# Reordering the weight splits against the PSUM copies, with private part buffers for one-group tables, stores moved to the scalar queue, and a shorter tail for the last table and the fallback flag

A Trainium2 kernel in raw Bass, reviewed for correctness before it was run.

## The reference

~~~python
import numpy as np
import jax
import jax.numpy as jnp
def _softmax(x, axis=-1):
    return jax.nn.softmax(x, axis=axis)
def _gelu(x):
    return jax.nn.gelu(x, approximate=True)
def _silu(x):
    return jax.nn.silu(x)
def _sigmoid(x):
    return jax.nn.sigmoid(x)
def _layernorm(x, axis=-1, eps=1e-05):
    m = jnp.mean(x, axis=axis, keepdims=True)
    v = jnp.var(x, axis=axis, keepdims=True)
    return (x - m) / jnp.sqrt(v + eps)
def _scatter_add(tgt, idx, src, axis=0):
    return tgt.at[idx].add(src)
def _segment_sum(src, seg, n):
    return jax.ops.segment_sum(src, seg, n)
kernel_name = 'mk_rec_standalone_d1_rec_r8_ec5f32'
def setup_inputs(seed: int=0):
    np.random.seed(seed)
    _w = jnp.asarray
    def _rec_inputs():
        import jax
        import jax.numpy as jnp
        _rk = jax.random.key(seed)
        r_x0 = jax.random.bernoulli(jax.random.fold_in(_rk, 1), 1e-05, (1024, 12500)).astype(jnp.float32)
        r_x1 = jax.random.bernoulli(jax.random.fold_in(_rk, 2), 2e-05, (1024, 6250)).astype(jnp.float32)
        r_x2 = jax.random.bernoulli(jax.random.fold_in(_rk, 3), 5e-05, (1024, 2500)).astype(jnp.float32)
        r_x3 = jax.random.bernoulli(jax.random.fold_in(_rk, 4), 0.0001, (1024, 1250)).astype(jnp.float32)
        r_x4 = jax.random.bernoulli(jax.random.fold_in(_rk, 5), 0.0002, (1024, 625)).astype(jnp.float32)
        r_x5 = jax.random.bernoulli(jax.random.fold_in(_rk, 6), 0.0005, (1024, 250)).astype(jnp.float32)
        r_x6 = jax.random.bernoulli(jax.random.fold_in(_rk, 7), 0.001, (1024, 1000)).astype(jnp.float32)
        r_x7 = jax.random.bernoulli(jax.random.fold_in(_rk, 8), 0.002, (1024, 500)).astype(jnp.float32)
        r_x8 = jax.random.bernoulli(jax.random.fold_in(_rk, 9), 0.005, (1024, 200)).astype(jnp.float32)
        r_x9 = jax.random.bernoulli(jax.random.fold_in(_rk, 10), 0.01, (1024, 100)).astype(jnp.float32)
        return (r_x0, r_x1, r_x2, r_x3, r_x4, r_x5, r_x6, r_x7, r_x8, r_x9)
    r_x0, r_x1, r_x2, r_x3, r_x4, r_x5, r_x6, r_x7, r_x8, r_x9 = _rec_inputs()
    def _L0_rec_setup():
        import jax, jax.numpy as jnp
        import numpy as np
        VOCABS = [12500, 6250, 2500, 1250, 625, 250, 1000, 500, 200, 100]
        BATCH = 1024
        EMB_DIM = 64
        key = jax.random.key(seed)
        inp = {}
        for i, v in enumerate(VOCABS):
            key, k_idx, k_w = jax.random.split(key, 3)
            idx = jax.random.randint(k_idx, (BATCH,), 0, v)
            inp[f'x{i}'] = jax.nn.one_hot(idx, v, dtype=jnp.float32)
            inp[f'w{i}'] = jax.random.normal(k_w, (v, EMB_DIM), dtype=jnp.float32) * 0.05
        return inp
    _L0_rec_all = _L0_rec_setup()
    _L0_rec_in = {k: v for k, v in _L0_rec_all.items() if k in ('w0', 'w1', 'w2', 'w3', 'w4', 'w5', 'w6', 'w7', 'w8', 'w9')}
    del _L0_rec_all
    return {'r_x0': r_x0, 'r_x1': r_x1, 'r_x2': r_x2, 'r_x3': r_x3, 'r_x4': r_x4, 'r_x5': r_x5, 'r_x6': r_x6, 'r_x7': r_x7, 'r_x8': r_x8, 'r_x9': r_x9, 'L0_rec_w0': _L0_rec_in['w0'], 'L0_rec_w1': _L0_rec_in['w1'], 'L0_rec_w2': _L0_rec_in['w2'], 'L0_rec_w3': _L0_rec_in['w3'], 'L0_rec_w4': _L0_rec_in['w4'], 'L0_rec_w5': _L0_rec_in['w5'], 'L0_rec_w6': _L0_rec_in['w6'], 'L0_rec_w7': _L0_rec_in['w7'], 'L0_rec_w8': _L0_rec_in['w8'], 'L0_rec_w9': _L0_rec_in['w9']}
def reference(r_x0, r_x1, r_x2, r_x3, r_x4, r_x5, r_x6, r_x7, r_x8, r_x9, L0_rec_w0, L0_rec_w1, L0_rec_w2, L0_rec_w3, L0_rec_w4, L0_rec_w5, L0_rec_w6, L0_rec_w7, L0_rec_w8, L0_rec_w9):
    import jax
    import jax.numpy as jnp
    def _L0_rec_ref(x0, x1, x2, x3, x4, x5, x6, x7, x8, x9, w0, w1, w2, w3, w4, w5, w6, w7, w8, w9):
        import jax, jax.numpy as jnp
        import numpy as np
        VOCABS = [12500, 6250, 2500, 1250, 625, 250, 1000, 500, 200, 100]
        BATCH = 1024
        EMB_DIM = 64
        xs = [x0, x1, x2, x3, x4, x5, x6, x7, x8, x9]
        ws = [w0, w1, w2, w3, w4, w5, w6, w7, w8, w9]
        embs = [jnp.dot(x, w) for x, w in zip(xs, ws)]
        emb_sum = embs[0]
        q_emb = jnp.dot(xs[0] ** 2, ws[0] ** 2)
        for i in range(1, len(xs)):
            emb_sum = emb_sum + embs[i]
            q_emb = q_emb + jnp.dot(xs[i] ** 2, ws[i] ** 2)
        fm_ans = 0.5 * (emb_sum ** 2 - q_emb)
        return jnp.concatenate([fm_ans] + embs, axis=-1)
    y = _L0_rec_ref(r_x0, r_x1, r_x2, r_x3, r_x4, r_x5, r_x6, r_x7, r_x8, r_x9, L0_rec_w0, L0_rec_w1, L0_rec_w2, L0_rec_w3, L0_rec_w4, L0_rec_w5, L0_rec_w6, L0_rec_w7, L0_rec_w8, L0_rec_w9)
    return y
_drawn_inputs = setup_inputs
def setup_inputs(seed=0):
    import zlib
    import numpy as np
    out = dict(_drawn_inputs(seed))
    spreads = {}
    factors = {}
    for name, (base, spread) in spreads.items():
        noise = np.random.default_rng([zlib.crc32(name.encode()), seed]).standard_normal(out[name].shape)
        drawn = base * np.exp(spread * noise) if base else spread * noise
        out[name] = jnp.asarray(drawn.astype(out[name].dtype))
    for name, factor in factors.items():
        out[name] = (out[name] * factor).astype(out[name].dtype)
    return out
~~~

## The kernel before

This version passed the check below.

~~~python
from contextlib import ExitStack
import concourse.bass as bass
from concourse import mybir
ALU = mybir.AluOpType
ACT = mybir.ActivationFunctionType
F32 = mybir.dt.float32
BF16 = mybir.dt.bfloat16
I32 = mybir.dt.int32
P = 128
D = 64
BATCH = 1024
NB = BATCH // P
PARTS = 6
PD = PARTS * D
VOCABS = [12500, 6250, 2500, 1250, 625, 250, 1000, 500, 200, 100]
NT = len(VOCABS)
TILES = [-(-v // P) for v in VOCABS]
ORDER = [
    (8, [[1, 1]]),
    (6, [[4, 4]]),
    (7, [[2, 2]]),
    (0, [[4, 3]] * 14),
    (4, [[3, 2]]),
    (1, [[4, 3]] * 7),
    (9, [[1]]),
    (2, [[2, 2]] * 5),
    (5, [[2]]),
    (3, [[4, 2], [3, 1]]),
]
SLOTS = 4
CHUNK = 4
GROUP = 8
NGROUPS = sum(len(groups) for _, groups in ORDER)
NCHUNKS = sum(len(g) for _, groups in ORDER for g in groups)
class Group:
    def __init__(self, table, index, chunk, tile, sizes):
        self.table, self.index, self.chunk, self.tile, self.sizes = table, index, chunk, tile, sizes
        self.tiles = sum(sizes)
        self.last = False
def plan():
    tables, index, chunk = [], 0, 0
    for table, sizes in ORDER:
        groups, tile = [], 0
        for s in sizes:
            groups.append(Group(table, index, chunk, tile, s))
            index, chunk, tile = index + 1, chunk + len(s), tile + sum(s)
        assert tile == TILES[table]
        groups[-1].last = True
        pairs = (len(groups) - 2) // 2
        looped = pairs > 1 and all(len(s) * 2 == SLOTS and s == sizes[0] for s in sizes)
        n = 2 * pairs if looped else 0
        tables.append((table, groups[0], groups[1:3] if looped else [], pairs if looped else 0,
                       groups[1 + n:], groups[-1]))
    return tables
def groups_in_order():
    index = chunk = 0
    for table, sizes in ORDER:
        for s in sizes:
            yield Group(table, index, chunk, 0, s)
            index, chunk = index + 1, chunk + len(s)
def rec_kernel(nc, xs, ws, out):
    tables = plan()
    chunks_before = [g.chunk for g in groups_in_order()]
    w_first = {}
    total = 0
    for t, _ in ORDER:
        w_first[t] = total
        total += TILES[t]
    x_dram = [x.rearrange("(p t) b -> p (t b)", p=P) for x in xs]
    w_dram = [w.rearrange("(p t) d -> p (t d)", p=P) for w in ws]
    with ExitStack() as ctx:
        def sb(name, shape, dt):
            return ctx.enter_context(nc.sbuf_tensor(name, shape, dt))
        def sem(name):
            return ctx.enter_context(nc.semaphore(name))
        sums = ctx.enter_context(nc.psum_tensor("sums", [P, NB, 512], F32))
        w_all = sb("w_all", [P, total * D], F32)
        x_ring = [sb(f"x_ring{s}", [P, CHUNK * BATCH], F32) for s in range(SLOTS)]
        parts = [sb(f"parts{i}", [P, GROUP, PD], BF16) for i in range(2)]
        w_now = sb("w_now", [P, GROUP, D], F32)
        w_rest = sb("w_rest", [P, GROUP, D], F32)
        w_square = sb("w_square", [P, GROUP, D], F32)
        q_rest = sb("q_rest", [P, GROUP, D], F32)
        differs = [sb(f"differs{i}", [P, CHUNK * BATCH], BF16) for i in range(2)]
        odd_counts = sb("odd_counts", [P, NCHUNKS], F32)
        odd_total = sb("odd_total", [P, 1], F32)
        odd_flag = sb("odd_flag", [1, 1], I32)
        ones = sb("ones", [P, 1], F32)
        zeros = sb("zeros", [P, P], BF16)
        stage = sb("stage", [P, NB, PD], F32)
        low_sum = sb("low_sum", [P, NB, D], F32)
        emb_sum = sb("emb_sum", [P, NB, D], F32)
        q_sum = sb("q_sum", [P, NB, 3 * D], F32)
        out_sb = sb("out_sb", [P, NT + 1, NB, D], F32)
        w_landed = [sem(f"w_landed{t}") for t in range(NT)]
        x_landed = [sem(f"x_landed{s}") for s in range(SLOTS)]
        x_multiplied = sem("x_multiplied")
        x_checked = sem("x_checked")
        w_copied = sem("w_copied")
        w_high = sem("w_high")
        w_middle = sem("w_middle")
        w_rested = sem("w_rested")
        squared = sem("squared")
        q_high = sem("q_high")
        q_middle = sem("q_middle")
        q_rested = sem("q_rested")
        w_low = sem("w_low")
        parts_ready = sem("parts_ready")
        constants = sem("constants")
        bank_summed = sem("bank_summed")
        even_copied = sem("even_copied")
        odd_copied = sem("odd_copied")
        combined = sem("combined")
        table_out = sem("table_out")
        stage_used = sem("stage_used")
        odd_ready = sem("odd_ready")
        odd_summed = sem("odd_summed")
        flag_ready = sem("flag_ready")
        stored = sem("stored")
        gx_landed = sem("gx_landed")
        gx_ready = sem("gx_ready")
        g_multiplied = sem("g_multiplied")
        g_added = sem("g_added")
        g_chain = sem("g_chain")
        g_done = sem("g_done")
        block = ctx.enter_context(nc.Block())
        def run(eng, table, step, between=None):
            _, head, pair, pairs, rest, _ = table
            step(head, 0, head.chunk, head.index)
            if between:
                between()
            if pairs:
                with eng.Fori(0, pairs) as i:
                    for group in pair:
                        step(group, i, group.chunk + SLOTS * i, group.index + 2 * i)
            for group in rest:
                step(group, 0, group.chunk, group.index)
        def wait_whole(eng, n, b):
            if b < NB - 1:
                eng.wait_ge(bank_summed, (NB - 1) * n + b + 1)
            else:
                last = tables[n][5]
                eng.wait_ge(x_multiplied, last.chunk + len(last.sizes))
        def w_tiles(group, i):
            at = (w_first[group.table] + group.tile + 2 * group.tiles * i) * D
            return w_all[:, bass.ds(at, group.tiles * D)].rearrange("p (t d) -> p t d", d=D)
        @block.sync
        def _(sp):
            def load(group, i, k, g):
                at = group.tile + 2 * group.tiles * i
                for c, n in enumerate(group.sizes):
                    slot = (group.chunk + c) % SLOTS
                    if group.chunk + c >= SLOTS:
                        sp.wait_ge(x_multiplied, k + (c + 1 - SLOTS))
                        sp.wait_ge(x_checked, k + (c + 1 - SLOTS))
                    sp.dma_start(x_ring[slot][:, 0:n * BATCH],
                                 x_dram[group.table][:, bass.ds(at * BATCH, n * BATCH)]
                                 ).then_inc(x_landed[slot], 16)
                    at = at + n
            for table in tables:
                run(sp, table, load)
            for n, (t, _) in enumerate(ORDER):
                sp.wait_ge(table_out, n + 1)
                sp.dma_start(out[t + 1], out_sb[:, t + 1, :, :]).then_inc(stored, 16)
            sp.wait_ge(table_out, NT + 1)
            sp.dma_start(out[0], out_sb[:, 0, :, :]).then_inc(stored, 16)
            sp.wait_ge(stored, 16 * (NT + 1))
            sp.wait_ge(flag_ready, 1)
            odd = sp.value_load(odd_flag[0:1, 0:1], min_val=0, max_val=1)
            with sp.If(odd != 0):
                for n, (t, _) in enumerate(ORDER):
                    base = w_first[t]
                    with sp.Fori(0, TILES[t]) as i:
                        sp.wait_ge(g_multiplied, base + i + 1)
                        sp.dma_start(x_ring[0][:, 0:BATCH],
                                     x_dram[t][:, bass.ds(i * BATCH, BATCH)]).then_inc(gx_landed, 16)
                sp.wait_ge(g_done, 1)
                for t in range(NT + 1):
                    sp.dma_start(out[t], out_sb[:, t, :, :]).then_inc(stored, 16)
                sp.wait_ge(stored, 2 * 16 * (NT + 1))
        @block.scalar
        def _(act):
            for t, _ in ORDER:
                act.dma_start(w_all[:, w_first[t] * D:(w_first[t] + TILES[t]) * D],
                              w_dram[t]).then_inc(w_landed[t], 16)
            def split(group, i, k, g):
                part = parts[group.index % 2][:, 0:group.tiles, :]
                if group.index >= 2:
                    act.wait_ge(x_multiplied, k - (group.chunk - chunks_before[group.index - 1]))
                act.wait_ge(w_copied, g + 1)
                nc.scalar.activation(part[:, :, 0:D], w_now[:, 0:group.tiles, :], ACT.Copy).then_inc(w_high, 1)
                act.wait_ge(squared, g + 1)
                nc.scalar.activation(part[:, :, 3 * D:4 * D], w_square[:, 0:group.tiles, :],
                                     ACT.Copy).then_inc(q_high, 1)
                act.wait_ge(w_rested, g + 1)
                nc.scalar.activation(part[:, :, D:2 * D], w_rest[:, 0:group.tiles, :],
                                     ACT.Copy).then_inc(w_middle, 1)
                act.wait_ge(q_rested, g + 1)
                nc.scalar.activation(part[:, :, 4 * D:5 * D], q_rest[:, 0:group.tiles, :],
                                     ACT.Copy).then_inc(q_middle, 1)
            def to_stage(n):
                if n:
                    act.wait_ge(stage_used, n)
                for b in range(0, NB, 2):
                    wait_whole(act, n, b)
                    nc.scalar.activation(stage[:, b, :], sums[:, b, 0:PD], ACT.Copy
                                         ).then_inc(even_copied, 1)
            for n, table in enumerate(tables):
                run(act, table, split, (lambda m=n - 1: to_stage(m)) if n else None)
            to_stage(NT - 1)
        @block.gpsimd
        def _(pool):
            def split(group, i, k, g):
                part = parts[group.index % 2][:, 0:group.tiles, :]
                w = w_now[:, 0:group.tiles, :]
                rest, square = w_rest[:, 0:group.tiles, :], w_square[:, 0:group.tiles, :]
                qrest = q_rest[:, 0:group.tiles, :]
                if group.index:
                    pool.wait_ge(parts_ready, g)
                pool.wait_ge(w_landed[group.table], 16)
                nc.gpsimd.tensor_copy(w, w_tiles(group, i)).then_inc(w_copied, 1)
                pool.wait_ge(w_copied, g + 1)
                nc.gpsimd.tensor_tensor(square, w, w, ALU.mult).then_inc(squared, 1)
                pool.wait_ge(w_high, g + 1)
                nc.gpsimd.tensor_tensor(rest, w, part[:, :, 0:D], ALU.subtract).then_inc(w_rested, 1)
                pool.wait_ge(q_high, g + 1)
                nc.gpsimd.tensor_tensor(qrest, square, part[:, :, 3 * D:4 * D], ALU.subtract
                                        ).then_inc(q_rested, 1)
                pool.wait_ge(w_middle, g + 1)
                nc.gpsimd.tensor_tensor(part[:, :, 2 * D:3 * D], rest, part[:, :, D:2 * D],
                                        ALU.subtract).then_inc(w_low, 1)
                pool.wait_ge(q_middle, g + 1)
                nc.gpsimd.tensor_tensor(part[:, :, 5 * D:6 * D], qrest, part[:, :, 4 * D:5 * D],
                                        ALU.subtract).then_inc(parts_ready, 1)
            for table in tables:
                run(pool, table, split)
        @block.tensor
        def _(pe):
            def multiply(group, i, k, g):
                part = parts[group.index % 2]
                pe.wait_ge(w_low, g + 1)
                pe.wait_ge(parts_ready, g + 1)
                tile = 0
                for c, n in enumerate(group.sizes):
                    slot = (group.chunk + c) % SLOTS
                    pe.wait_ge(x_landed[slot], 16 * ((group.chunk + c) // SLOTS + 1 + i))
                    x = x_ring[slot][:, :].bitcast(BF16).rearrange("p (t b h) -> p t b h", h=2, b=BATCH)
                    for t in range(n):
                        tile += 1
                        whole = group.last and tile == group.tiles
                        for b in range(NB):
                            last = nc.tensor.matmul(sums[:, b, 0:PD], x[:, t, b * P:(b + 1) * P, 1],
                                                    part[:, tile - 1, :], start=False, stop=False,
                                                    skip_group_check=True)
                            if whole and b < NB - 1:
                                last.then_inc(bank_summed, 1)
                    last.then_inc(x_multiplied, 1)
            pe.wait_ge(constants, 1)
            for n, table in enumerate(tables):
                for b in range(NB):
                    if n:
                        pe.wait_ge(odd_copied if b % 2 else even_copied,
                                   NB // 2 * (n - 1) + b // 2 + 1)
                    nc.tensor.matmul(sums[:, b, PD:PD + 1], zeros[:, :], zeros[:, 0:1],
                                     start=True, stop=True, skip_group_check=True)
                run(pe, table, multiply)
            pe.wait_ge(constants, 2)
            pe.wait_ge(even_copied, NB // 2 * NT)
            pe.wait_ge(odd_ready, 1)
            nc.tensor.matmul(sums[0:1, 0, PD:PD + 1], odd_total[:, :], ones[:, :], start=True,
                             stop=True, skip_group_check=True).then_inc(odd_summed, 1)
            pe.wait_ge(flag_ready, 1)
            odd = pe.value_load(odd_flag[0:1, 0:1], min_val=0, max_val=1)
            with pe.If(odd != 0):
                w_tile, wq_tile = w_rest[:, 0, :], w_square[:, 0, :]
                for t, _ in ORDER:
                    base = w_first[t]
                    with pe.Fori(0, TILES[t]) as i:
                        pe.wait_ge(gx_landed, 16 * (base + i + 1))
                        pe.wait_ge(gx_ready, base + i + 1)
                        for b in range(NB):
                            nc.tensor.matmul(sums[:, b, 0:D], x_ring[0][:, b * P:(b + 1) * P],
                                             w_tile, start=True, stop=True, skip_group_check=True)
                            last = nc.tensor.matmul(sums[:, b, D:2 * D], x_ring[1][:, b * P:(b + 1) * P],
                                                    wq_tile, start=False, stop=True,
                                                    skip_group_check=True)
                        last.then_inc(g_multiplied, 1)
        @block.vector
        def _(dve):
            nc.vector.memset(zeros[:, :], 0.0).then_inc(constants, 1)
            nc.vector.memset(ones[:, :], 1.0).then_inc(constants, 1)
            nc.vector.memset(emb_sum[:, :, :], 0.0).then_inc(constants, 1)
            nc.vector.memset(q_sum[:, :, :], 0.0).then_inc(constants, 1)
            def check(group, i, k, g):
                for c, n in enumerate(group.sizes):
                    slot = (group.chunk + c) % SLOTS
                    dve.wait_ge(x_landed[slot], 16 * ((group.chunk + c) // SLOTS + 1 + i))
                    if group.chunk + c >= 2:
                        dve.wait_ge(x_checked, k + c - 1)
                    x = x_ring[slot][:, 0:n * BATCH]
                    nc.vector.scalar_tensor_tensor(out=differs[(group.chunk + c) % 2][:, 0:n * BATCH], in0=x, scalar=0.0,
                                                   in1=x, op0=ALU.is_gt, op1=ALU.not_equal,
                                                   accum_out=odd_counts[:, bass.ds(k + c, 1)]
                                                   ).then_inc(x_checked, 1)
            chain = [0]
            def link(ins, done):
                ins.then_inc(done, 1)
                chain[0] += 1
                dve.wait_ge(done, chain[0])
            def to_stage(n):
                for b in range(1, NB, 2):
                    wait_whole(dve, n, b)
                    nc.vector.tensor_copy(stage[:, b, :], sums[:, b, 0:PD]).then_inc(odd_copied, 1)
            def combine(n):
                t = ORDER[n][0]
                emb = out_sb[:, t + 1, :, :]
                if n == 0:
                    dve.wait_ge(constants, 4)
                dve.wait_ge(even_copied, NB // 2 * (n + 1))
                dve.wait_ge(odd_copied, NB // 2 * (n + 1))
                link(nc.vector.tensor_tensor(low_sum[:, :, :], stage[:, :, D:2 * D],
                                             stage[:, :, 2 * D:3 * D], ALU.add), combined)
                link(nc.vector.tensor_tensor(emb, low_sum[:, :, :], stage[:, :, 0:D], ALU.add), combined)
                link(nc.vector.tensor_tensor(q_sum[:, :, :], q_sum[:, :, :], stage[:, :, 3 * D:6 * D],
                                             ALU.add), combined)
                nc.vector.tensor_tensor(emb_sum[:, :, :], emb_sum[:, :, :], emb, ALU.add
                                        ).then_inc(stage_used, 1)
                dve.wait_ge(stage_used, n + 1)
                nc.vector.nop().then_inc(table_out, 1)
            for n, table in enumerate(tables):
                run(dve, table, check, (lambda m=n - 1: combine(m)) if n else None)
                to_stage(n)
            dve.wait_ge(x_checked, NCHUNKS)
            nc.vector.tensor_reduce(odd_total[:, :], odd_counts[:, :], mybir.AxisListType.X,
                                    ALU.add).then_inc(odd_ready, 1)
            combine(NT - 1)
            fm = out_sb[:, 0, :, :]
            link(nc.vector.tensor_tensor(low_sum[:, :, :], q_sum[:, :, D:2 * D],
                                         q_sum[:, :, 2 * D:3 * D], ALU.add), combined)
            link(nc.vector.tensor_tensor(low_sum[:, :, :], low_sum[:, :, :], q_sum[:, :, 0:D],
                                         ALU.add), combined)
            link(nc.vector.tensor_tensor(fm, emb_sum[:, :, :], emb_sum[:, :, :], ALU.mult), combined)
            link(nc.vector.tensor_tensor(fm, fm, low_sum[:, :, :], ALU.subtract), combined)
            nc.vector.tensor_scalar(fm, fm, 0.5, None, ALU.mult).then_inc(table_out, 1)
            dve.wait_ge(odd_summed, 1)
            nc.vector.tensor_scalar(odd_flag[0:1, 0:1], sums[0:1, 0, PD:PD + 1], 1.0, None,
                                    ALU.min).then_inc(flag_ready, 1)
            dve.wait_ge(flag_ready, 1)
            odd = dve.value_load(odd_flag[0:1, 0:1], min_val=0, max_val=1)
            with dve.If(odd != 0):
                steps = [0]
                def g_link(ins):
                    ins.then_inc(g_chain, 1)
                    steps[0] += 1
                    dve.wait_ge(g_chain, steps[0])
                q = q_sum[:, :, 0:D]
                dve.wait_ge(stored, 16 * (NT + 1))
                dve.wait_ge(x_multiplied, NCHUNKS)
                dve.wait_ge(parts_ready, NGROUPS)
                nc.vector.nop().then_inc(g_multiplied, 1)
                g_link(nc.vector.memset(q_sum[:, :, :], 0.0))
                g_link(nc.vector.memset(emb_sum[:, :, :], 0.0))
                for t, _ in ORDER:
                    base = w_first[t]
                    emb = out_sb[:, t + 1, :, :]
                    g_link(nc.vector.memset(emb, 0.0))
                    with dve.Fori(0, TILES[t]) as i:
                        dve.wait_ge(gx_landed, 16 * (base + i + 1))
                        w = w_all[:, bass.ds((base + i) * D, D)]
                        nc.vector.tensor_tensor(x_ring[1][:, 0:BATCH], x_ring[0][:, 0:BATCH],
                                                x_ring[0][:, 0:BATCH], ALU.mult)
                        nc.vector.tensor_tensor(w_square[:, 0, :], w, w, ALU.mult)
                        nc.vector.tensor_copy(w_rest[:, 0, :], w).then_inc(gx_ready, 1)
                        dve.wait_ge(g_multiplied, base + i + 2)
                        nc.vector.tensor_tensor(emb, emb, sums[:, :, 0:D], ALU.add)
                        nc.vector.tensor_tensor(q, q, sums[:, :, D:2 * D], ALU.add).then_inc(g_added, 1)
                        dve.wait_ge(g_added, base + i + 1)
                    g_link(nc.vector.tensor_tensor(emb_sum[:, :, :], emb_sum[:, :, :], emb, ALU.add))
                g_link(nc.vector.tensor_tensor(fm, emb_sum[:, :, :], emb_sum[:, :, :], ALU.mult))
                g_link(nc.vector.tensor_tensor(fm, fm, q, ALU.subtract))
                nc.vector.tensor_scalar(fm, fm, 0.5, None, ALU.mult).then_inc(g_done, 1)
def kernel(**inputs):
    import numpy as _np
    import concourse.bacc as _bacc
    from concourse.bass_utils import run_bass_kernel_spmd as _run
    nc = _bacc.Bacc("TRN2", target_bir_lowering=False, num_devices=1)
    arrays, xs, ws = {}, [], []
    for i, tiles in enumerate(TILES):
        x, w = _np.asarray(inputs[f"r_x{i}"]), _np.asarray(inputs[f"L0_rec_w{i}"])
        pad = ((0, tiles * P - VOCABS[i]), (0, 0))
        for name, a, aps in ((f"in_x{i}_dram", x.T, xs), (f"in_w{i}_dram", w, ws)):
            a = _np.ascontiguousarray(_np.pad(a, pad))
            arrays[name] = a
            aps.append(nc.dram_tensor(name, a.shape, F32, kind="ExternalInput").ap())
    out = nc.dram_tensor("out_0_dram", (NT + 1, P, NB, D), F32, kind="ExternalOutput").ap()
    rec_kernel(nc, xs, ws, out)
    r = _run(nc, [arrays], core_ids=[0])
    got = r.results[0]["out_0_dram"]
    return _np.ascontiguousarray(got.transpose(2, 1, 0, 3).reshape(BATCH, (NT + 1) * D))
~~~

## The change

The change lets the scalar and GpSimd engines split weights of coming tables before the copy-out of an earlier table blocks them, following an explicit `STEPS` list. Tables with a single group get their own part buffer, and the others share two buffers guarded by `free_after`. Finished tables are stored from the scalar queue during the run. The last table is reduced straight from PSUM, half by half, with its square sums shared between VectorE and GpSimd, and the odd-input flag moves to ScalarE.

~~~diff
--- before.py
+++ after.py
@@ -26,42 +26,64 @@
     (2, [[2, 2]] * 5),
     (5, [[2]]),
     (3, [[4, 2], [3, 1]]),
 ]
+STEPS = [
+    ("load", 8), ("load", 6), ("load", 7), ("load", 0), ("load", 4),
+    ("head", 8), ("head", 6), ("stage", 8), ("head", 7), ("stage", 6), ("head", 0), ("stage", 7),
+    ("load", 1), ("load", 9), ("head", 4), ("rest", 0), ("head", 1), ("stage", 0), ("stage", 4),
+    ("load", 2), ("load", 5), ("head", 9), ("rest", 1), ("head", 2), ("stage", 1), ("stage", 9),
+    ("load", 3), ("head", 5), ("rest", 2), ("head", 3), ("stage", 2), ("stage", 5), ("rest", 3),
+]
 SLOTS = 4
 CHUNK = 4
 GROUP = 8
 NGROUPS = sum(len(groups) for _, groups in ORDER)
 NCHUNKS = sum(len(g) for _, groups in ORDER for g in groups)
 class Group:
-    def __init__(self, table, index, chunk, tile, sizes):
-        self.table, self.index, self.chunk, self.tile, self.sizes = table, index, chunk, tile, sizes
+    def __init__(self, table, chunk, tile, sizes):
+        self.table, self.chunk, self.tile, self.sizes = table, chunk, tile, sizes
         self.tiles = sum(sizes)
         self.last = False
+        self.split = self.buffer = self.free_after = None
+class Table:
+    def __init__(self, table, sizes, chunk):
+        self.table, self.groups, tile = table, [], 0
+        for s in sizes:
+            self.groups.append(Group(table, chunk, tile, s))
+            chunk, tile = chunk + len(s), tile + sum(s)
+        assert tile == TILES[table]
+        self.groups[-1].last = True
+        self.end = chunk
+        pairs = (len(sizes) - 2) // 2
+        self.pairs = pairs if pairs > 1 else 0
+        if self.pairs:
+            assert all(2 * len(s) == SLOTS and s == sizes[0] for s in sizes)
+        self.looped = self.groups[1:3] if self.pairs else []
+        self.straight = self.groups[1 + 2 * self.pairs:]
 def plan():
-    tables, index, chunk = [], 0, 0
-    for table, sizes in ORDER:
-        groups, tile = [], 0
-        for s in sizes:
-            groups.append(Group(table, index, chunk, tile, s))
-            index, chunk, tile = index + 1, chunk + len(s), tile + sum(s)
-        assert tile == TILES[table]
-        groups[-1].last = True
-        pairs = (len(groups) - 2) // 2
-        looped = pairs > 1 and all(len(s) * 2 == SLOTS and s == sizes[0] for s in sizes)
-        n = 2 * pairs if looped else 0
-        tables.append((table, groups[0], groups[1:3] if looped else [], pairs if looped else 0,
-                       groups[1 + n:], groups[-1]))
+    tables, chunk = {}, 0
+    for t, sizes in ORDER:
+        tables[t] = Table(t, sizes, chunk)
+        chunk = tables[t].end
+    split, shared = 0, []
+    for step, t in STEPS:
+        if step not in ("head", "rest"):
+            continue
+        for group in tables[t].groups[:1] if step == "head" else tables[t].groups[1:]:
+            group.split, split = split, split + 1
+            if len(tables[t].groups) == 1:
+                group.buffer = f"parts_of_{t}"
+                continue
+            group.buffer = f"parts{len(shared) % 2}"
+            if group in tables[t].looped:
+                group.free_after = group.chunk - len(group.sizes)
+            elif len(shared) >= 2:
+                group.free_after = shared[-2].chunk + len(shared[-2].sizes)
+            shared.append(group)
     return tables
-def groups_in_order():
-    index = chunk = 0
-    for table, sizes in ORDER:
-        for s in sizes:
-            yield Group(table, index, chunk, 0, s)
-            index, chunk = index + 1, chunk + len(s)
 def rec_kernel(nc, xs, ws, out):
     tables = plan()
-    chunks_before = [g.chunk for g in groups_in_order()]
     w_first = {}
     total = 0
     for t, _ in ORDER:
         w_first[t] = total
@@ -75,14 +97,18 @@
             return ctx.enter_context(nc.semaphore(name))
         sums = ctx.enter_context(nc.psum_tensor("sums", [P, NB, 512], F32))
         w_all = sb("w_all", [P, total * D], F32)
         x_ring = [sb(f"x_ring{s}", [P, CHUNK * BATCH], F32) for s in range(SLOTS)]
-        parts = [sb(f"parts{i}", [P, GROUP, PD], BF16) for i in range(2)]
+        parts = {f"parts{i}": sb(f"parts{i}", [P, GROUP - 1, PD], BF16) for i in range(2)}
+        for t, table in tables.items():
+            if len(table.groups) == 1:
+                name = table.groups[0].buffer
+                parts[name] = sb(name, [P, TILES[t], PD], BF16)
         w_now = sb("w_now", [P, GROUP, D], F32)
         w_rest = sb("w_rest", [P, GROUP, D], F32)
         w_square = sb("w_square", [P, GROUP, D], F32)
         q_rest = sb("q_rest", [P, GROUP, D], F32)
-        differs = [sb(f"differs{i}", [P, CHUNK * BATCH], BF16) for i in range(2)]
+        differs = [sb(f"differs{i}", [P, CHUNK * BATCH], mybir.dt.uint8) for i in range(2)]
         odd_counts = sb("odd_counts", [P, NCHUNKS], F32)
         odd_total = sb("odd_total", [P, 1], F32)
         odd_flag = sb("odd_flag", [1, 1], I32)
         ones = sb("ones", [P, 1], F32)
@@ -90,8 +116,10 @@
         stage = sb("stage", [P, NB, PD], F32)
         low_sum = sb("low_sum", [P, NB, D], F32)
         emb_sum = sb("emb_sum", [P, NB, D], F32)
         q_sum = sb("q_sum", [P, NB, 3 * D], F32)
+        q_total = sb("q_total", [P, NB, D], F32)
+        q_last = sb("q_last", [P, NB, D], F32)
         out_sb = sb("out_sb", [P, NT + 1, NB, D], F32)
         w_landed = [sem(f"w_landed{t}") for t in range(NT)]
         x_landed = [sem(f"x_landed{s}") for s in range(SLOTS)]
         x_multiplied = sem("x_multiplied")
@@ -110,9 +138,13 @@
         bank_summed = sem("bank_summed")
         even_copied = sem("even_copied")
         odd_copied = sem("odd_copied")
         combined = sem("combined")
-        table_out = sem("table_out")
+        fm_ready = sem("fm_ready")
+        last_emb = sem("last_emb")
+        last_q_copied = sem("last_q_copied")
+        last_q_summed = sem("last_q_summed")
+        q_chain = sem("q_chain")
         stage_used = sem("stage_used")
         odd_ready = sem("odd_ready")
         odd_summed = sem("odd_summed")
         flag_ready = sem("flag_ready")
@@ -123,25 +155,23 @@
         g_added = sem("g_added")
         g_chain = sem("g_chain")
         g_done = sem("g_done")
         block = ctx.enter_context(nc.Block())
-        def run(eng, table, step, between=None):
-            _, head, pair, pairs, rest, _ = table
-            step(head, 0, head.chunk, head.index)
-            if between:
-                between()
-            if pairs:
-                with eng.Fori(0, pairs) as i:
-                    for group in pair:
-                        step(group, i, group.chunk + SLOTS * i, group.index + 2 * i)
-            for group in rest:
-                step(group, 0, group.chunk, group.index)
+        def run_head(eng, table, step):
+            group = table.groups[0]
+            step(group, 0, group.chunk, group.split)
+        def run_rest(eng, table, step):
+            if table.pairs:
+                with eng.Fori(0, table.pairs) as i:
+                    for group in table.looped:
+                        step(group, i, group.chunk + SLOTS * i, group.split + 2 * i)
+            for group in table.straight:
+                step(group, 0, group.chunk, group.split)
         def wait_whole(eng, n, b):
             if b < NB - 1:
                 eng.wait_ge(bank_summed, (NB - 1) * n + b + 1)
             else:
-                last = tables[n][5]
-                eng.wait_ge(x_multiplied, last.chunk + len(last.sizes))
+                eng.wait_ge(x_multiplied, tables[ORDER[n][0]].end)
         def w_tiles(group, i):
             at = (w_first[group.table] + group.tile + 2 * group.tiles * i) * D
             return w_all[:, bass.ds(at, group.tiles * D)].rearrange("p (t d) -> p t d", d=D)
         @block.sync
@@ -156,18 +186,18 @@
                     sp.dma_start(x_ring[slot][:, 0:n * BATCH],
                                  x_dram[group.table][:, bass.ds(at * BATCH, n * BATCH)]
                                  ).then_inc(x_landed[slot], 16)
                     at = at + n
-            for table in tables:
-                run(sp, table, load)
-            for n, (t, _) in enumerate(ORDER):
-                sp.wait_ge(table_out, n + 1)
-                sp.dma_start(out[t + 1], out_sb[:, t + 1, :, :]).then_inc(stored, 16)
-            sp.wait_ge(table_out, NT + 1)
+            for t, _ in ORDER:
+                run_head(sp, tables[t], load)
+                run_rest(sp, tables[t], load)
+            sp.wait_ge(last_emb, 2)
+            sp.dma_start(out[ORDER[-1][0] + 1], out_sb[:, ORDER[-1][0] + 1, :, :]).then_inc(stored, 16)
+            sp.wait_ge(fm_ready, 1)
             sp.dma_start(out[0], out_sb[:, 0, :, :]).then_inc(stored, 16)
+            sp.wait_ge(flag_ready, 1)
+            odd = sp.value_load(odd_flag[0:1, 0:1], min_val=0, max_val=P * NCHUNKS * CHUNK * BATCH)
             sp.wait_ge(stored, 16 * (NT + 1))
-            sp.wait_ge(flag_ready, 1)
-            odd = sp.value_load(odd_flag[0:1, 0:1], min_val=0, max_val=1)
             with sp.If(odd != 0):
                 for n, (t, _) in enumerate(ORDER):
                     base = w_first[t]
                     with sp.Fori(0, TILES[t]) as i:
@@ -179,15 +209,15 @@
                     sp.dma_start(out[t], out_sb[:, t, :, :]).then_inc(stored, 16)
                 sp.wait_ge(stored, 2 * 16 * (NT + 1))
         @block.scalar
         def _(act):
-            for t, _ in ORDER:
+            def load(t):
                 act.dma_start(w_all[:, w_first[t] * D:(w_first[t] + TILES[t]) * D],
                               w_dram[t]).then_inc(w_landed[t], 16)
             def split(group, i, k, g):
-                part = parts[group.index % 2][:, 0:group.tiles, :]
-                if group.index >= 2:
-                    act.wait_ge(x_multiplied, k - (group.chunk - chunks_before[group.index - 1]))
+                part = parts[group.buffer][:, 0:group.tiles, :]
+                if group.free_after is not None:
+                    act.wait_ge(x_multiplied, k - (group.chunk - group.free_after))
                 act.wait_ge(w_copied, g + 1)
                 nc.scalar.activation(part[:, :, 0:D], w_now[:, 0:group.tiles, :], ACT.Copy).then_inc(w_high, 1)
                 act.wait_ge(squared, g + 1)
                 nc.scalar.activation(part[:, :, 3 * D:4 * D], w_square[:, 0:group.tiles, :],
@@ -200,23 +230,40 @@
                                      ACT.Copy).then_inc(q_middle, 1)
             def to_stage(n):
                 if n:
                     act.wait_ge(stage_used, n)
+                    t = ORDER[n - 1][0]
+                    act.dma_start(out[t + 1], out_sb[:, t + 1, :, :]).then_inc(stored, 16)
                 for b in range(0, NB, 2):
                     wait_whole(act, n, b)
                     nc.scalar.activation(stage[:, b, :], sums[:, b, 0:PD], ACT.Copy
                                          ).then_inc(even_copied, 1)
-            for n, table in enumerate(tables):
-                run(act, table, split, (lambda m=n - 1: to_stage(m)) if n else None)
-            to_stage(NT - 1)
+            for step, t in STEPS:
+                if step == "load":
+                    load(t)
+                elif step == "head":
+                    run_head(act, tables[t], split)
+                elif step == "rest":
+                    run_rest(act, tables[t], split)
+                else:
+                    to_stage([u for u, _ in ORDER].index(t))
+            act.wait_ge(stage_used, NT - 1)
+            t = ORDER[-2][0]
+            act.dma_start(out[t + 1], out_sb[:, t + 1, :, :]).then_inc(stored, 16)
+            wait_whole(act, NT - 1, NB - 1)
+            nc.scalar.activation(stage[:, NB // 2:, 3 * D:], sums[:, NB // 2:, 3 * D:PD], ACT.Copy
+                                 ).then_inc(last_q_copied, 1)
+            act.wait_ge(odd_summed, 1)
+            nc.scalar.activation(odd_flag[0:1, 0:1], sums[0:1, NB - 1, PD:PD + 1], ACT.Copy
+                                 ).then_inc(flag_ready, 1)
         @block.gpsimd
         def _(pool):
             def split(group, i, k, g):
-                part = parts[group.index % 2][:, 0:group.tiles, :]
+                part = parts[group.buffer][:, 0:group.tiles, :]
                 w = w_now[:, 0:group.tiles, :]
                 rest, square = w_rest[:, 0:group.tiles, :], w_square[:, 0:group.tiles, :]
                 qrest = q_rest[:, 0:group.tiles, :]
-                if group.index:
+                if group.split:
                     pool.wait_ge(parts_ready, g)
                 pool.wait_ge(w_landed[group.table], 16)
                 nc.gpsimd.tensor_copy(w, w_tiles(group, i)).then_inc(w_copied, 1)
                 pool.wait_ge(w_copied, g + 1)
@@ -231,14 +278,24 @@
                                         ALU.subtract).then_inc(w_low, 1)
                 pool.wait_ge(q_middle, g + 1)
                 nc.gpsimd.tensor_tensor(part[:, :, 5 * D:6 * D], qrest, part[:, :, 4 * D:5 * D],
                                         ALU.subtract).then_inc(parts_ready, 1)
-            for table in tables:
-                run(pool, table, split)
+            for step, t in STEPS:
+                if step == "head":
+                    run_head(pool, tables[t], split)
+                elif step == "rest":
+                    run_rest(pool, tables[t], split)
+            q = q_last[:, NB // 2:, :]
+            pool.wait_ge(last_q_copied, 1)
+            nc.gpsimd.tensor_tensor(q, stage[:, NB // 2:, 4 * D:5 * D], stage[:, NB // 2:, 5 * D:],
+                                    ALU.add).then_inc(q_chain, 1)
+            pool.wait_ge(q_chain, 1)
+            nc.gpsimd.tensor_tensor(q, q, stage[:, NB // 2:, 3 * D:4 * D], ALU.add
+                                    ).then_inc(last_q_summed, 1)
         @block.tensor
         def _(pe):
             def multiply(group, i, k, g):
-                part = parts[group.index % 2]
+                part = parts[group.buffer]
                 pe.wait_ge(w_low, g + 1)
                 pe.wait_ge(parts_ready, g + 1)
                 tile = 0
                 for c, n in enumerate(group.sizes):
@@ -255,23 +312,25 @@
                             if whole and b < NB - 1:
                                 last.then_inc(bank_summed, 1)
                     last.then_inc(x_multiplied, 1)
             pe.wait_ge(constants, 1)
-            for n, table in enumerate(tables):
+            for n, (t, _) in enumerate(ORDER):
                 for b in range(NB):
                     if n:
                         pe.wait_ge(odd_copied if b % 2 else even_copied,
                                    NB // 2 * (n - 1) + b // 2 + 1)
                     nc.tensor.matmul(sums[:, b, PD:PD + 1], zeros[:, :], zeros[:, 0:1],
                                      start=True, stop=True, skip_group_check=True)
-                run(pe, table, multiply)
+                run_head(pe, tables[t], multiply)
+                run_rest(pe, tables[t], multiply)
             pe.wait_ge(constants, 2)
-            pe.wait_ge(even_copied, NB // 2 * NT)
+            pe.wait_ge(last_q_copied, 1)
+            pe.wait_ge(last_emb, 2)
             pe.wait_ge(odd_ready, 1)
-            nc.tensor.matmul(sums[0:1, 0, PD:PD + 1], odd_total[:, :], ones[:, :], start=True,
+            nc.tensor.matmul(sums[0:1, NB - 1, PD:PD + 1], odd_total[:, :], ones[:, :], start=True,
                              stop=True, skip_group_check=True).then_inc(odd_summed, 1)
             pe.wait_ge(flag_ready, 1)
-            odd = pe.value_load(odd_flag[0:1, 0:1], min_val=0, max_val=1)
+            odd = pe.value_load(odd_flag[0:1, 0:1], min_val=0, max_val=P * NCHUNKS * CHUNK * BATCH)
             with pe.If(odd != 0):
                 w_tile, wq_tile = w_rest[:, 0, :], w_square[:, 0, :]
                 for t, _ in ORDER:
                     base = w_first[t]
@@ -325,29 +384,47 @@
                                              ALU.add), combined)
                 nc.vector.tensor_tensor(emb_sum[:, :, :], emb_sum[:, :, :], emb, ALU.add
                                         ).then_inc(stage_used, 1)
                 dve.wait_ge(stage_used, n + 1)
-                nc.vector.nop().then_inc(table_out, 1)
-            for n, table in enumerate(tables):
-                run(dve, table, check, (lambda m=n - 1: combine(m)) if n else None)
-                to_stage(n)
+            for n, (t, _) in enumerate(ORDER):
+                run_head(dve, tables[t], check)
+                if n:
+                    combine(n - 1)
+                if n == NT - 1:
+                    link(nc.vector.tensor_tensor(low_sum[:, :, :], q_sum[:, :, D:2 * D],
+                                                 q_sum[:, :, 2 * D:3 * D], ALU.add), combined)
+                    link(nc.vector.tensor_tensor(q_total[:, :, :], low_sum[:, :, :],
+                                                 q_sum[:, :, 0:D], ALU.add), combined)
+                run_rest(dve, tables[t], check)
+                if n < NT - 1:
+                    to_stage(n)
             dve.wait_ge(x_checked, NCHUNKS)
             nc.vector.tensor_reduce(odd_total[:, :], odd_counts[:, :], mybir.AxisListType.X,
                                     ALU.add).then_inc(odd_ready, 1)
-            combine(NT - 1)
+            emb = out_sb[:, ORDER[-1][0] + 1, :, :]
+            def over_parts(to, banks, first):
+                return nc.vector.tensor_reduce(
+                    to[:, banks, :], sums[:, banks, first:first + 3 * D].rearrange(
+                        "p b (k d) -> p b d k", k=3), mybir.AxisListType.X, ALU.add)
+            lower, upper = slice(0, NB // 2), slice(NB // 2, NB)
+            wait_whole(dve, NT - 1, NB // 2 - 1)
+            over_parts(emb, lower, 0).then_inc(last_emb, 1)
+            link(over_parts(q_last, lower, 3 * D), combined)
+            dve.wait_ge(last_q_copied, 1)
+            over_parts(emb, upper, 0).then_inc(last_emb, 1)
+            dve.wait_ge(last_emb, 2)
             fm = out_sb[:, 0, :, :]
-            link(nc.vector.tensor_tensor(low_sum[:, :, :], q_sum[:, :, D:2 * D],
-                                         q_sum[:, :, 2 * D:3 * D], ALU.add), combined)
-            link(nc.vector.tensor_tensor(low_sum[:, :, :], low_sum[:, :, :], q_sum[:, :, 0:D],
+            link(nc.vector.tensor_tensor(emb_sum[:, :, :], emb_sum[:, :, :], emb, ALU.add), combined)
+            link(nc.vector.scalar_tensor_tensor(out=fm, in0=emb_sum[:, :, :], scalar=0.5,
+                                                in1=emb_sum[:, :, :], op0=ALU.mult, op1=ALU.mult),
+                 combined)
+            dve.wait_ge(last_q_summed, 1)
+            link(nc.vector.tensor_tensor(q_total[:, :, :], q_total[:, :, :], q_last[:, :, :],
                                          ALU.add), combined)
-            link(nc.vector.tensor_tensor(fm, emb_sum[:, :, :], emb_sum[:, :, :], ALU.mult), combined)
-            link(nc.vector.tensor_tensor(fm, fm, low_sum[:, :, :], ALU.subtract), combined)
-            nc.vector.tensor_scalar(fm, fm, 0.5, None, ALU.mult).then_inc(table_out, 1)
-            dve.wait_ge(odd_summed, 1)
-            nc.vector.tensor_scalar(odd_flag[0:1, 0:1], sums[0:1, 0, PD:PD + 1], 1.0, None,
-                                    ALU.min).then_inc(flag_ready, 1)
+            nc.vector.scalar_tensor_tensor(out=fm, in0=q_total[:, :, :], scalar=-0.5, in1=fm,
+                                           op0=ALU.mult, op1=ALU.add).then_inc(fm_ready, 1)
             dve.wait_ge(flag_ready, 1)
-            odd = dve.value_load(odd_flag[0:1, 0:1], min_val=0, max_val=1)
+            odd = dve.value_load(odd_flag[0:1, 0:1], min_val=0, max_val=P * NCHUNKS * CHUNK * BATCH)
             with dve.If(odd != 0):
                 steps = [0]
                 def g_link(ins):
                     ins.then_inc(g_chain, 1)
~~~

## The check

The check is the build for the chip, then a run in the instruction-level simulator with its race detector on. The run must end, and the outputs must be finite and agree with the reference within bounds. The ways it can end:

A. it passes
B. a data race: two accesses to the same memory (SBUF, PSUM or DRAM) that nothing orders, a PSUM bank conflict among them
C. a semaphore race: a wait that different increments can meet, or an increment or clear that is not ordered with a wait and can change what the wait sees
D. deadlock or hang: instructions wait on each other for ever, whether the build finds the cycle, the simulator stops, or the run times out
E. NaN or inf turns up in an output or on the way
F. wrong values: finite, but they differ from the reference by more than the check allows
G. a read of memory that was never written or still holds another tile's data, or an access out of bounds
H. the build refuses the kernel: no space, an operand or instruction that the hardware rules do not allow, or a check of the builder such as low-precision accumulation
I. the chip stops the program with an error

## The review, before the run

**Split numbering.** `STEPS` gives splits 8:0, 6:1, 7:2, 0 head:3, 4:4, 0 rest:5–17, 1 head:18, 9:19, 1 rest:20–25, 2 head:26, 5:27, 2 rest:28–31, 3:32–33. That is 34, equal to `NGROUPS`. ScalarE and GpSimd follow the same order, so each `g + 1` count matches. TensorE takes them in `ORDER`, but its waits are on monotone totals. All ten `load` steps precede the matching head.

**Shared part buffers.** The largest shared group has 7 tiles, which fits `GROUP - 1`. Buffers alternate over the shared list.
- Table 0 pairs use `parts1`, `parts0` with waits 6+4i and 8+4i. The earlier user of each buffer ends at or before those counts.
- Table 0's last group waits 30 and the head of 1 waits 32.
- Table 1's loop waits 36+4i and 38+4i; the previous `parts1` user ends at 34 and the head of 1 at 38. Its last two groups wait 44 and 46.
- Table 2 waits 48, 50, 53, 55, 57; table 3 waits 59 and 61.

Each is the end chunk of the previous user or later. Private buffers are written once.

**Deadlock.** This was the first suspicion, because ScalarE now splits ahead of its copies.
- Head 1 waits for 32 chunks before stage 0. Table 0's splits and stage 7 are already behind it.
- Rest 1 waits from 36, with stages 0 and 4 done.
- Head 2 waits for 48, which needs only rest 1.
- Rest 2 needs 53, which needs stage 9's copies, already issued.
- Head 3 needs 59, before stages 2 and 5, and rest 3 needs 61, after stages 2 and 5.
- VectorE's `combine(n - 1)` waits on the matching stage. No ScalarE step before that stage needs a chunk VectorE has yet to check. For example, `combine(7)` follows the check of chunk 61, while head 3 needs only 59 multiplied.

No cycle was found.

**Counts.** Nine stages give 36 even and 36 odd copies, as `combine(8)` and the last bank resets require. `stage_used` reaches 9. Stores are eight in `to_stage`, one after the loop and two on sync: 11, matching `16 * (NT + 1)`. Every `link` shares `combined` and one counter. No wait on the removed `table_out` remains.

**Last table in PSUM.** `wait_whole(dve, NT - 1, NB // 2 - 1)` waits for 67 of 70 increments, so banks 0–3 are final while TensorE works on 4–7. ScalarE reads 4–7 after 66 chunks. VectorE reads 4–7 only after `last_q_copied`. The flag matmul on bank 7 waits for `last_q_copied` and `last_emb` 2. No two engines share a bank.

**Stage and q buffers.** ScalarE rewrites the upper part of `stage` after `stage_used` 9, so VectorE's reads are over. GpSimd writes `q_last` upper, VectorE lower; `last_q_summed` and `combined` order the final add. `q_total` is fully written before use.

**Output rows.** `stage_used` follows the linked write of `emb`, so ScalarE's DMA reads finished data. `fm_ready` guards row 0.

**Flag.** ScalarE writes int32 after `odd_summed`; all three readers wait on `flag_ready`. The new maximum, 34,603,008, fits an int32. The inputs are 0 or 1, so the branch is not taken.

**Numerics.** `0.5*s*s - 0.5*q` is the reference formula, and the three-part sums stay fp32. A uint8 `differs` holds only 0 and 1; the accumulator stays fp32.

**Space, the least trusted place.** Per partition: weights 50,944; x ring 65,536; parts 27,648; split scratch 8,192; `differs` 8,192; `stage` 12,288; sums 14,336; output 22,528; small tensors about 530. The total is near 210,200 bytes. The Trainium skill's SBUF page leaves about 208 KiB, 212,992 bytes, after the descriptor scratch. It fits by under 3 KB; a bf16 `differs` would not. The four-dimensional `tensor_reduce` with a three-dimensional output and the uint8 output are the other builder risks.

Chances: A 86%, B 4%, C 1%, D 2%, E 0.5%, F 2%, G 0.5%, H 3.5%, I 0.5%.

Forecast: A

## The result

The version passed the check.

## An earlier try

An earlier version of this change failed with a data race:

~~~text
RaceCondition: Single-core race (core 0)
WRITE(parts1) without proper synchronization with prior op READ(parts1) which is PE instruction #208, but this WRITE is only synchronized with PE instructions through #200.
Prior Instruction I-1386 :  PE Matmult out=[dt.float32@sums_set+3584:[[4096, 128], [1, 384]]] in=[dt.bfloat16@parts1_set:[[2688, 128], [1, 384]], dt.bfloat16@x_ring0_set+1793:[[8192, 128], [2, 128]]] start_tensor_calc=False stop_tensor_calc=False tile_size=(128, 128) tile_position=(0, 0) 
Current Instruction I-518 : ACT Activation wait:S[w_copied]>=R[Activation_tmp_515] out=[dt.bfloat16@parts1_set:[[2688, 128], [384, 7], [1, 64]]] in=[dt.float32@w_now_set:[[512, 128], [1, 448]], 0, 1, 0] func=ActivationFunctionType.Copy  update:S[w_high]++1
~~~

From that version to this one:

~~~diff
--- before.py
+++ after.py
@@ -75,11 +75,10 @@
                 group.buffer = f"parts_of_{t}"
                 continue
             group.buffer = f"parts{len(shared) % 2}"
-            if len(shared) >= 2:
-                before = shared[-2]
-                group.free_after = before.chunk + len(before.sizes)
-                if group in tables[t].looped:
-                    group.free_after = group.chunk - len(group.sizes)
+            if group in tables[t].looped:
+                group.free_after = group.chunk - len(group.sizes)
+            elif len(shared) >= 2:
+                group.free_after = shared[-2].chunk + len(shared[-2].sizes)
             shared.append(group)
     return tables
 def rec_kernel(nc, xs, ws, out):
~~~

## Why

**Shared part buffers.** The earlier try decides this place. Table 0's head is the first entry in `shared`, so the first looped group meets `len(shared) == 1`. The earlier version set `free_after` only under `len(shared) >= 2`, so this group kept `None` and never waited on `x_multiplied`, on any trip.

That is right for trip 0, the first use of `parts1`. It is wrong from trip 1, when the previous user is the same group one trip back. Trip 1 needs chunks 8 and 9 multiplied, a count of 10. ScalarE's last wait on `x_multiplied` was the second looped group's in trip 0, at 8.

The race message fits by counting matmuls from 1. Tables 8, 6 and 7 take 24, 72 and 40, which makes 136. Table 0's eight bank resets and seven head tiles bring it to 200. The first tile of the first looped group ends on bank 7 at 208. The message says synchronized through #200, prior read #208. Its operands agree: `sums_set+3584` is bank 7, and `x_ring0` is the slot of chunk 8.

The passing version tests `if group in tables[t].looped:` first and sets `group.free_after = group.chunk - len(group.sizes)`. The waits become 6+4i for `parts1` and 8+4i for `parts0`. In trip 1 the first is 10. Each equals the end of that buffer's previous use one trip back; for `parts0` in trip 0 it is the head's end, 8. In trip 0 the wait of 6 is not needed and does no harm.

GpSimd's writes to the same buffers follow ScalarE's through `pool.wait_ge(w_middle, g + 1)` and `pool.wait_ge(q_middle, g + 1)`, so ScalarE's one wait covers them.

**Splits ahead of copies.** ScalarE runs `("head", 1)` before `("stage", 0)`. That head waits for 32 chunks. Table 0 ends at a count of 34, and of ScalarE's copies its bank resets need only stage 7's, which are earlier in `STEPS`. Had `("rest", 1)` stood above `("stage", 0)`, ScalarE would wait for 36 chunks. Chunks 34 and 35 are table 4's, whose resets wait for the even copies of stage 0, later in ScalarE's code. That order would deadlock; it was not run.

**Last table read from PSUM.** `wait_whole(dve, NT - 1, NB // 2 - 1)` asks for 67 of 70 bank increments, so VectorE reads banks 0–3 after they are final. Banks 4–7 go to ScalarE first, then to VectorE after `dve.wait_ge(last_q_copied, 1)`. The flag matmul on bank 7 waits for `last_q_copied` and `last_emb` at 2. Without `last_q_copied` on VectorE, both engines could read one bank together, and VectorE could read banks 4–7 before TensorE has finished them; not run.

**Stores and sums.** ScalarE stores table n-1 after `act.wait_ge(stage_used, n)`, which follows the linked write of that table's output. Eight stores in `to_stage`, one after the loop and two on sync make the 11 that `16 * (NT + 1)` expects. The upper half of `q_last` is ordered by `last_q_summed`, the lower half by `link`.

**Space and operands.** The earlier try and this version both reached the simulator with the same buffers, and with the same instructions but for the added ScalarE wait, so the build accepts the uint8 `differs` and the reduce from PSUM.

**Not settled.** The inputs are all 0 or 1, so `odd` is zero and the fallback body was not run. Whether each remaining wait is the smallest that suffices was not tested.

## On a chip

By the code, the 0/1 inputs keep the flag at zero, so the fallback and the int32 conversion of a nonzero count stay untried on a chip as well as in the simulator. The tail lets VectorE read banks 0–3 while TensorE may still write 4–7; the Trainium skill's PSUM page reports different banks running clean, but no chip run of this kernel is shown.

## The review in hindsight

The forecast was right. The step that decided it is "Table 0 pairs use `parts1`, `parts0` with waits 6+4i and 8+4i", which is exactly where the earlier try raced. With the old condition, the first of those waits would not have existed.

One point is right but not written out. The next sentence, "The earlier user of each buffer ends at or before those counts", gives no numbers for the loop's own trips. From trip 1 the earlier user of `parts1` is the same group one trip back, ending at 6+4i. Writing that out for trip 1, 10 against 10, would have closed the point.

The review named SBUF space as the least trusted place. Its sum of about 210,200 bytes agrees with the build accepting the kernel. The earlier race shows that the buffer guards were the more delicate part.

## What to carry to other kernels

When a buffer's release count is worked out at build time and the group also stands for later trips of a loop, check trip 1 as well as trip 0: the first use may need no wait while the second does. Look for a condition such as "at least two earlier users" that also skips the loop-carried case. When splits are moved ahead of copies on one engine, compare each wait's count with the highest count reachable from the copies already issued before it.
